# A change to a kernel

A Trainium2 kernel in raw Bass. Each change is traced through the code before it is run; then its result is given, and at the end why.

## The inputs

From the reference program:

~~~python
kernel_name = 'mk_gnn_ffn_d1_gnn_r8_256db6'
~~~

The reference program's inputs, by name, type and shape:

~~~text
x: float32 [2500, 256]
src: int32 [80000]
dst: int32 [80000]
L0_gnn_W: float32 [4, 256, 64]
L0_gnn_a_src: float32 [4, 64]
L0_gnn_a_dst: float32 [4, 64]
L0_ffn_gamma: float32 [256]
L0_ffn_beta: float32 [256]
L0_ffn_Wr: float32 [256, 8]
L0_ffn_br: float32 [8]
L0_ffn_W1: float32 [8, 256, 512]
L0_ffn_b1: float32 [8, 512]
L0_ffn_W2: float32 [8, 512, 256]
L0_ffn_b2: float32 [8, 256]
~~~

## The kernel

This version passes the check below. Parts that the changes do not touch are left out, as marked.

~~~python
import concourse.bass as bass
from concourse import mybir
from contextlib import ExitStack
class Chain:
    def __init__(self, eng, sem):
        self.eng, self.sem, self.done, self.trip, self.per_trip, self.base = eng, sem, 0, 0, 0, 0
    def link(self, ins):
        self.done += 1
        ins.then_inc(self.sem, 1)
        self.eng.wait_ge(self.sem, self.done + self.trip * self.per_trip)
    def enter(self, trip, per_trip):
        self.trip, self.per_trip, self.base = trip, per_trip, self.done
# ... lines 13 to 16 left out
def gat_moe_kernel(nc, x, src, dst, gnn_w, a_src, a_dst, gamma, beta, wr, br, w1, b1, w2, b2, out):
    fp32, bf16, i32 = mybir.dt.float32, mybir.dt.bfloat16, mybir.dt.int32
    ALU = mybir.AluOpType
    ACT = mybir.ActivationFunctionType
    AX = mybir.AxisListType
    P = 128
    N, F = x.shape
    H, _, FO = gnn_w.shape
    HF = H * FO
    KF = F // P
    E = src.shape[0]
    TPR = 5
    RL = TPR * P
    Q = E // RL
    assert Q * RL == E and Q <= P
    NB = (N + P - 1) // P
    LASTB = N - (NB - 1) * P
# ... lines 34 to 37 left out
    MW = HF + H
    NE, _, HID = w1.shape
    FC = HID // P
    BS = 256
    BM = BS // P
    TOP = 2
    NBLK = (TOP * N + NE * (BS - 1)) // BS
    EG = (N + BS - 1) // BS
    BIG = 1e38
    EPS = 1e-5
    h_tab = nc.dram_tensor("h_tab", (NB * P, HF), fp32).ap()
# ... lines 49 to 56 stand in the diff
    ctx = ExitStack()
    with ctx:
        def sb(name, shape, dt=fp32):
            return ctx.enter_context(nc.sbuf_tensor(name, shape, dt))
        def sem(name):
            return ctx.enter_context(nc.semaphore(name))
        psum = ctx.enter_context(nc.psum_tensor("psum", [P, 8, 512], fp32))
        bank = [psum[:, i, :] for i in range(8)]
        ring = sb("ring", [P, RING, TPR, MW])
# ... lines 66 to 109 left out
        exA_flat = sb("exA_flat", [P, H * RL])
# ... lines 111 to 114 left out
        OHS = 5
        shared = sb("shared", [P, OHS * RL])
# ... lines 117 to 119 left out
        acc = sb("acc", [P, NB, MW])
        acc_flat = acc[:, :, :].rearrange("p b w -> p (b w)")
        mxB = acc_flat[:, 0:H * RL].rearrange("p (h j) -> p h j", h=H)
        after = H * RL + TPR * H * NB
# ... lines 124 to 138 left out
        ident = sb("ident", [P, P])
        ones = sb("ones", [P, P])
        iota_f = sb("iota_f", [P, P])
        pcol = sb("pcol", [P, 1])
# ... lines 143 to 148 left out
        beta_i = sb("beta_i", [1, G], i32)
        tau_i = sb("tau_i", [1, G], i32)
        slot_i = sb("slot_i", [1, G], i32)
        left_i = sb("left_i", [1, LEFT], i32)
# ... lines 153 to 169 stand in the diff
        xn1 = late(NB * F).rearrange("p (b f) -> p b f", b=NB)
# ... lines 171 to 177 stand in the diff
        incl = late(NE * NB).rearrange("p (e b) -> p e b", e=NE)
        carry_on = late(NE * NB).rearrange("p (e b) -> p e b", e=NE)
        e_less = late(NE)
        gran = late(EG)
        n_blk, n_incl, n_excl = late(NE), late(NE), late(NE)
        n_cmp = late(NE * EG).rearrange("p (e g) -> p e g", e=NE)
# ... lines 184 to 190 stand in the diff
        W2_FIRST = (NE * FC * F - NB * F) // (FC * F)
        x_again = w2_flat[:, NE * FC * F - NB * F:].rearrange("p (b f) -> p b f", b=NB)
        w1_now = late(2 * KF * HID).rearrange("p (u k h) -> p u k h", u=2, k=KF)
        xs_in = late(2 * BM * F).rearrange("p (u m f) -> p u m f", u=2, m=BM)
        xsT = late(2 * KF * BS).rearrange("p (u k n) -> p u k n", u=2, k=KF)
# ... lines 196 to 204 stand in the diff
        left_ready = sem("left_ready")
        e_copied, t3_ready = sem("e_copied"), sem("t3_ready")
# ... lines 207 to 215 left out
        var_ready, std_ready = sem("var_ready"), sem("std_ready")
# ... lines 217 to 237 left out
        iota_ps = bank[7][:, 0:P]
        ex_ps = bank[6][:, 0:OHS * TPR * H].rearrange("p (u w) -> p u w", u=OHS)
# ... lines 240 to 261 stand in the diff
        @block.sync
        def _(sp):
# ... lines 264 to 266 left out
            for lo, hi in ((1, 65), (65, Q - 1)):
                sp.dma_start(dst_i[lo:hi, 1:RL + 1], dst_rows[lo:hi, :]).then_inc(dst_in, 16)
# ... lines 269 to 277 left out
            full = (NB - 1) * P
            sp.dma_start(xs0[:, 0:NB - 1, :], x[0:full, :].rearrange("(b p) f -> p b f", p=P))\
              .then_inc(x_in, 16)
            sp.dma_start(xs0[0:LASTB, NB - 1, :], x[full:N, :]).then_inc(x_in, 16)
# ... lines 282 to 307 left out
            with sp.Fori(1, Q // OHS, 1) as i:
                for u in range(OHS):
                    lo_row(i * OHS + u, u, i)
# ... lines 311 to 362 stand in the diff
                pool.memset(m[:, :], 0.0).then_inc(s_pool, 1)
            pool.memset(ones[:, :], 1.0).then_inc(s_const, 1)
# ... lines 365 to 378 left out
            for b in range(NB):
                if b >= ROWBUF:
                    pool.wait_ge(rows_used, b - ROWBUF + 1)
                pool.indirect_dma_start(
                    out=drow[:, b % ROWBUF, :], out_offset=None, in_=dst_tab,
                    in_offset=bass.IndirectOffsetOnAxis(ap=qi[:, b:b + 1], axis=0))\
# ... lines 385 to 389 left out
            def gather_row(trip, u, first=False, exact=False):
# ... lines 391 to 400 left out
                for r in range(TPR):
                    pool.indirect_dma_start(
                        out=ring[:, u, r, 0:HF], out_offset=None, in_=h_tab,
                        in_offset=bass.IndirectOffsetOnAxis(ap=picks[:, u, r:r + 1], axis=0))\
# ... lines 405 to 412 left out
            for b in range(NB):
                pool.indirect_dma_start(
                    out=ed_tab, out_offset=bass.IndirectOffsetOnAxis(ap=spos[:, b:b + 1], axis=0),
                    in_=e_node[:, b, H:2 * H], in_offset=None).then_inc(ed_put, 16)
# ... lines 417 to 421 left out
            with pool.Fori(1, 1 + LEFT // RING, 1) as trip:
                for u in range(RING):
                    gather_row(trip, u, exact=True)
# ... lines 425 to 449 stand in the diff
            pe.wait_ge(s_const, NCONST)
            pe.wait_ge(edges_f, 1)
            for r in range(TPR):
                for n, row in enumerate((src_f[0:Q, :], dst_f[0:Q, 1:RL + 1])):
                    to = bank[4 + n][:, r * Q:(r + 1) * Q] if r < 4 else bank[6][:, n * Q:(n + 1) * Q]
                    last = pe.transpose(to, row[:, r * P:(r + 1) * P], ident[0:Q, 0:Q])
            last.then_inc(edges_T, 1)
# ... lines 457 to 463 left out
            def transposes(i):
# ... lines 465 to 467 left out
                for b in range(2):
                    for k in range(KF):
                        last = pe.transpose(bank[i % 2][:, (b * KF + k) * P:(b * KF + k + 1) * P],
                                            xs0[:, 2 * i + b, k * P:(k + 1) * P], ident[:, :])
                last.then_inc(xT_done, 1)
            def project(i):
# ... lines 474 to 476 left out
                for b in range(2):
                    for k in range(KF):
                        last = pe.matmul(bank[2 + 2 * (i % 2) + b][:, 0:wide], xT0[:, i % 2, b, k, :],
                                         w_ext[:, k, :], start=(k == 0), stop=(k == KF - 1))
                last.then_inc(h_done, 1)
# ... lines 482 to 493 left out
            for n in range(3):
                last = pe.transpose(bank[7][0:H, n * Q:(n + 1) * Q], coef[0:Q, n * H:(n + 1) * H],
                                    ident[0:Q, 0:Q])
            last.then_inc(coefT_done, 1)
            def look_up(q, u, n, first=False):
# ... lines 499 to 501 left out
                for r in range(TPR):
                    for part in range(3):
                        last = pe.matmul(bank[u][:, r * H * NB:(r + 1) * H * NB],
# ... lines 505 to 507 left out
                last.then_inc(es_done, 1)
# ... lines 509 to 516 left out
            for r in range(TPR):
                if r >= 2:
                    pe.wait_ge(esB_copied, r - 1)
                for h in range(H):
                    last = pe.transpose(bank[5 + r % 2][0:Q, h * P:(h + 1) * P], exA[:, :, r, h],
                                        ident[:, :])
                last.then_inc(esT_done, 1)
            for n in range(3):
                pe.wait_ge(tails_ready, n + 1)
                tails = (mxB[0:Q, :, RL - 1], mxB[0:Q, :, RL - 1], bwdB[0:Q, :, 0])[n]
                pe.transpose(bank[7][0:H, 0:Q], tails, ident[0:Q, 0:Q]).then_inc(tailsT_done, 1)
                pe.wait_ge(rows_scanned, n + 1)
                pe.transpose(bank[7][0:Q, 256:256 + H], carry_row[:, (0, 0, 1)[n]:(0, 0, 1)[n] + Q],
                             ident[0:H, 0:H]).then_inc(carry_done, 1)
            for r in range(TPR):
# ... lines 532 to 534 left out
                for h in range(H):
                    last = pe.transpose(bank[5 + r % 2][:, h * Q:(h + 1) * Q],
                                        esB[0:Q, h, r * P:(r + 1) * P], ident[0:Q, 0:Q])
                last.then_inc(exT_done, 1)
            def group(i, u, first=False):
# ... lines 540 to 543 left out
                for r in range(TPR):
                    last = pe.matmul(bank[u][:, 0:MW], dst_oh[:, u, r, :],
                                     ring[:, bass.ds(slot, 1), r, :].rearrange("p s w -> p (s w)"),
                                     start=(r == 0), stop=(r == TPR - 1))
                last.then_inc(group_done, 1)
            for u in range(OHS):
                group(u, u, first=True)
            with pe.Fori(1, G // OHS, 1) as i:
                for u in range(OHS):
                    group(i * OHS + u, u)
# ... lines 554 to 576 stand in the diff
            for i in range(NB // 2):
                if i + 1 < NB // 2:
                    nodes_T(i + 1)
                router(i)
            pe.wait_ge(mask_ready, 1)
            mask_flat = mask.rearrange("p b e -> p (b e)")
# ... lines 583 to 599 stand in the diff
                for c in range(FC):
                    for k in range(KF):
                        last = pe.matmul(bank[2 + 2 * u + c // 2][:, c % 2 * BS:(c % 2 + 1) * BS],
                                         w1_now[:, u, k, c * P:(c + 1) * P], xsT[:, u, k, :],
                                         start=(k == 0), stop=(k == KF - 1))
                    if c % 2:
                        last.then_inc(l1_done, 1)
            def layer_2(j, u, first=False):
                e = pe.value_load(blk_e[0:1, bass.ds(j, 1)], min_val=0, max_val=NE - 1)
                pe.wait_ge(gelu_done, FC * (j + 1))
                if not first:
                    pe.wait_ge(y_ready, j - 1)
                for m in range(BM):
                    for c in range(FC):
                        last = pe.matmul(bank[6 + u][:, m * F:(m + 1) * F],
# ... lines 615 to 617 left out
                last.then_inc(l2_done, 1)
# ... lines 619 to 640 left out
        def _(act):
            act.wait_ge(edges_T, 1)
            for n, to in enumerate((srcA, dstA)):
                act.activation(to[:, 0:Q, 0:4], bank[4 + n][:, 0:4 * Q].rearrange("p (r q) -> p q r", r=4),
                               ACT.Copy).then_inc(edges_A, 1)
                act.activation(to[:, 0:Q, 4], bank[6][:, n * Q:(n + 1) * Q], ACT.Copy).then_inc(edges_A, 1)
            act.wait_ge(var_ready, 1)
            act.activation(rstd[:, :], sm1[:, :], ACT.Sqrt).then_inc(std_ready, 1)
            for i in range(NB // 2):
# ... lines 650 to 652 left out
                act.activation(xT0[:, i % 2, :, :, :].rearrange("p b k n -> p (b k n)"), bank[i % 2],
                               ACT.Copy).then_inc(xT_copied, 1)
# ... lines 655 to 660 left out
                act.activation(h_stage[:, i % 2, :, :], two[:, :, 0:HF], ACT.Copy).then_inc(h_copied, 1)
# ... lines 662 to 676 left out
            for r in range(TPR):
                act.wait_ge(esT_done, r + 1)
                act.activation(esB[0:Q, :, r * P:(r + 1) * P],
                               bank[5 + r % 2][0:Q, :].rearrange("q (h p) -> q h p", h=H),
                               ACT.Copy).then_inc(esB_copied, 1)
            for r in range(TPR):
                at = slice(r * P, (r + 1) * P)
                act.wait_ge(score_ready, r + 1)
                act.activation(esB[0:Q, :, at], esB[0:Q, :, at], ACT.Exp).then_inc(ex_ready, 1)
            for r in range(TPR):
                act.wait_ge(exT_done, r + 1)
                act.activation(exA[:, :, r, :].rearrange("p q h -> p h q"),
                               bank[5 + r % 2][:, 0:H * Q].rearrange("p (h q) -> p h q", h=H),
# ... lines 690 to 711 stand in the diff
                e = act.value_load(blk_e[0:1, bass.ds(j, 1)], min_val=0, max_val=NE - 1)
                if not first:
                    act.wait_ge(l2_done, j - 1)
                for c in range(FC):
                    if c % 2 == 0:
                        act.wait_ge(l1_done, FC // 2 * j + c // 2 + 1)
# ... lines 718 to 741 stand in the diff
            v.memset(dst_i[0:Q, :], -1).then_inc(pads_set, 1)
            v.memset(xs0[:, NB - 1, :], 0.0).then_inc(pads_set, 1)
# ... lines 744 to 761 left out
            v.tensor_scalar(minus_p[:, :], pcol[:, :], -1.0, None, ALU.mult).then_inc(minus_p_set, 1)
            v.wait_ge(w_in, 16 * KF)
# ... lines 764 to 769 left out
            v.nop().then_inc(wext_ready, 1)
# ... lines 771 to 777 left out
            for b in range(NB):
                last = v.bn_stats(st0[:, b, :], xs0[:, b, :])
# ... lines 780 to 786 left out
            v.tensor_scalar(sm1[:, :], sm1[:, :], 1.0 / F, EPS, ALU.mult, ALU.add).then_inc(var_ready, 1)
            v.wait_ge(std_ready, 1)
            c.link(v.reciprocal(rstd[:, :], rstd[:, :]))
            for b in range(NB):
                v.tensor_scalar(xs0[:, b, :], xs0[:, b, :], mean[:, b:b + 1], rstd[:, b:b + 1],
                                ALU.subtract, ALU.mult).then_inc(xn_ready, 1)
# ... lines 793 to 927 left out
            for r in range(TPR):
                at = slice(r * P, (r + 1) * P)
# ... lines 930 to 947 left out
            def dst_onehot(trip, u):
                t = trip * OHS + u
                tau = v.value_load(tau_i[0:1, bass.ds(t, 1)], min_val=0, max_val=Q - 1)
                v.scalar_tensor_tensor(
# ... lines 952 to 954 left out
                    .broadcast_to([P, TPR, P]), ALU.add, ALU.is_equal).then_inc(dst_oh_ready, 1)
            def flush(trip, u):
# ... lines 957 to 959 left out
                a = acc[:, bass.ds(blk, 1), :].rearrange("p b w -> p (b w)")
                v.tensor_tensor(a, a, bank[u][:, 0:MW], ALU.add).then_inc(flushed, 1)
# ... lines 962 to 968 stand in the diff
            stage_ex(0, first=True)
# ... lines 970 to 989 left out
            v.memset(x_again[:, NB - 1, :], 0.0).then_inc(x_pad_set, 1)
            c.link(v.tensor_scalar(rden, acc[:, :, HF:MW], 1e-9, None, ALU.max))
            c.link(v.reciprocal(rden, rden))
# ... lines 993 to 1006 stand in the diff
                c.link(v.tensor_tensor(tmp1[:, of], tmp1[:, of], tmp1[:, of], ALU.mult))
# ... lines 1008 to 1025 stand in the diff
            c.link(v.tensor_scalar(e_less, iota_f[:, 0:NE], float(NE), None, ALU.subtract))
# ... lines 1027 to 1047 stand in the diff
                return t.unsqueeze(2).broadcast_to([P, NB, NE])
            v.wait_ge(logits_done, NB // 2)
# ... lines 1050 to 1059 left out
            v.tensor_tensor(tmp1, top2, top1, ALU.subtract).then_inc(gap_ready, 1)
            c.link(v.tensor_tensor(mask, oh_a, oh_b, ALU.add))
            v.tensor_tensor(mask, mask, each_e(valid), ALU.mult).then_inc(mask_ready, 1)
# ... lines 1063 to 1079 left out
            c.link(v.tensor_tensor(n_excl, n_incl, n_blk, ALU.subtract))
            c.link(v.tensor_tensor(rank, rank, incl.rearrange("p e b -> p b e"), ALU.add))
            c.link(v.tensor_tensor(rank, rank, tot, ALU.subtract))
# ... lines 1083 to 1095 stand in the diff
                              w1_all[:, bass.ds(e, 1), :].rearrange("p e w -> p (e w)"))\
# ... lines 1097 to 1109 stand in the diff
            v.wait_ge(pos_ready, 1)
            v.wait_ge(w1_in, 16 * NE)
# ... lines 1112 to 1115 left out
            v.wait_ge(l1_done, FC // 2)
# ... lines 1117 to 1119 left out
            v.wait_ge(l1_done, FC // 2 * 2)
# ... lines 1121 to 1123 left out
            with v.Fori(1, (NBLK - 2) // 2, 1) as i:
                v.wait_ge(l1_done, FC // 2 * (2 * i + 1))
# ... lines 1126 to 1128 left out
                v.wait_ge(l1_done, FC // 2 * (2 * i + 2))
# ... lines 1130 to 1132 left out
            for j in range(2 * ((NBLK - 2) // 2), NBLK):
                if j + 2 < NBLK:
                    v.wait_ge(l1_done, FC // 2 * (j + 1))
# ... lines 1136 to 1150 stand in the diff
    import numpy as _np
    import concourse.bacc as _bacc
# ... lines 1153 to 1165 left out
~~~

## The check

Each version is built for the chip and then run in the instruction-level simulator with its race detector on. The run must end, and the outputs must be finite and agree with the reference within bounds. A version can fail by a data race, a semaphore race, a deadlock, NaN or inf, wrong values, a read of memory that it has not written, or a refusal by the build. The simulator fills memory that was never written with NaN and refuses most reads of bytes that still belong to an earlier tile.

## Change 1, to the kernel above

~~~diff
--- before.py
+++ after.py
@@ -49,8 +49,9 @@
     lo_tab = nc.dram_tensor("lo_tab", (Q, RL), bf16).ap()
     dst_tab = nc.dram_tensor("dst_tab", (Q, RL), fp32).ap()
     ed_tab = nc.dram_tensor("ed_tab", (E + NB * P, H), fp32).ap()
-    xs_tab = nc.dram_tensor("xs_tab", (NBLK * BS, F), fp32).ap()
-    ys_tab = nc.dram_tensor("ys_tab", (NBLK * BS, F), fp32).ap()
+    z_tab = nc.dram_tensor("z_tab", (NB * P, F), fp32).ap()
+    ys_tab = nc.dram_tensor("ys_tab", ((1 + TOP * NB) * P, F), fp32).ap()
+    NH = NBLK * BM
     ed_rows = ed_tab[0:E, :].rearrange("(q j) h -> q (j h)", q=Q)
     src_rows = src.rearrange("(q j) -> q j", q=Q)
     dst_rows = dst.rearrange("(q j) -> q j", q=Q)
@@ -153,17 +154,16 @@
         ring_slot = sb("ring_slot", [1, Q], i32)
         picks = sb("picks", [P, RING, TPR], i32)
         edB_flat = edB[:, :, :].rearrange("p j h -> p (j h)")
-        gamma_bc, beta_bc = edB_flat[:, 0:F], edB_flat[:, F:2 * F]
-        wr_sb = edB_flat[:, 2 * F:2 * F + KF * NE].rearrange("p (k e) -> p k e", k=KF)
-        at = 2 * F + KF * NE
+        wr_sb = edB_flat[:, 0:KF * NE].rearrange("p (k e) -> p k e", k=KF)
+        at = KF * NE
         br_bc = edB_flat[:, at:at + NE]
-        b1_rows = edB_flat[0:NE * FC, at + NE:at + NE + P]
-        b1_T = edB_flat[:, at + NE + P:at + NE + P + NE * FC]
-        at += NE + P + NE * FC
-        zero_width = NBLK * BS * F // P // 9
-        zero_src = edB_flat[:, 2 * F * KF:2 * F * KF + zero_width]
-        assert zero_width * 9 * P == NBLK * BS * F and at <= 2 * F * KF
-        assert 2 * F * KF + zero_width <= RL * H
+        NCOL = NE * FC + 2 * KF
+        col_rows = edB_flat[0:NCOL, at + NE:at + NE + P]
+        col_T = edB_flat[:, at + NE + P:at + NE + P + NCOL]
+        b1_T = col_T[:, 0:NE * FC]
+        gamma_col, beta_col = col_T[:, NE * FC:NE * FC + KF], col_T[:, NE * FC + KF:NCOL]
+        at += NE + P + NCOL
+        assert at <= RL * H
         b2_bc = esB[:, :, :].rearrange("p h j -> p (h j)")[:, 0:NE * F].rearrange("p (e f) -> p e f", e=NE)
         used[0] = 0
         late = early
@@ -171,7 +171,7 @@
         st1 = late(NB * 6).rearrange("p (b s) -> p b s", s=6)
         mean1, rstd1, shift1, tmp1, tmp2, top1, top2, w_a, w_b, valid = (late(NB) for _ in range(10))
         rden = late(NB * H).rearrange("p (b h) -> p b h", h=H)
-        xT1 = late(4 * F).rearrange("p (u b k n) -> p u b k n", u=2, b=2, k=KF)
+        xT1 = late(4 * F).rearrange("p (u k b n) -> p u k b n", u=2, b=2, k=KF)
         upper = late(P)
         lg, eq, oh_a, oh_b, mask, pos_e, rank, tot = (
             late(NB * NE).rearrange("p (b e) -> p b e", e=NE) for _ in range(8))
@@ -184,7 +184,17 @@
         blk_cmp = late(NBLK * (NE - 1)).rearrange("p (j e) -> p j e", j=NBLK)
         blk_f = late(NBLK)
         blk_e = late(NBLK, i32)[0:1, :]
-        pos_i = late(TOP * NB, i32).rearrange("p (k b) -> p k b", k=TOP)
+        PAIRS = TOP * NB
+        pos_i, lane_i, col_i = (late(PAIRS, i32) for _ in range(3))
+        lane_f = late(PAIRS // 2, bf16)
+        col_f = late(PAIRS)
+        pair_f = late(PAIRS)
+        iota_b = late(P // 2, bf16)
+        CH = 10
+        assert PAIRS % CH == 0
+        col_eq = late(2 * CH * NH // 2, bf16).rearrange("p (u i c) -> p u i c", u=2, i=CH)
+        who_b, who_t, node_f = late(NH), late(NH), late(NH)
+        node_ix, dest_ix = late(NH, i32), late(NH, i32)
         w1_all = late(NE * KF * HID).rearrange("p (e w) -> p e w", e=NE)
         w2_flat = late(NE * FC * F)
         w2_all = w2_flat.rearrange("p (e c f) -> p e c f", e=NE, c=FC)
@@ -196,9 +206,11 @@
         hT = exA_flat[:, 0:2 * FC * BS]\
             .rearrange("p (u c n) -> p u c n", u=2, c=FC)
         y_out = shared[:, 0:2 * BM * F].rearrange("p (u m f) -> p u m f", u=2, m=BM)
-        YS = 4
-        y_in = shared[:, 2 * BM * F:(2 * BM + YS * TOP) * F]\
-            .rearrange("p (u k f) -> p u k f", u=YS, k=TOP)
+        OUT_SET = 4
+        yA = xn1
+        yB = w1_all.rearrange("p e w -> p (e w)")[:, 0:NB * F].rearrange("p (b f) -> p b f", b=NB)
+        lane_oh = shared[:, 0:PAIRS * P // 2].bitcast(bf16).rearrange("p (i n) -> p i n", i=PAIRS)
+        col_oh = exA_flat[:, 0:PAIRS * NH].bitcast(bf16).rearrange("p (i s c) -> p i s c", i=PAIRS, s=2)
         assert used[0] <= RING * TPR * MW, used
         s_const = sem("s_const")
         s_pool = sem("s_pool")
@@ -240,22 +252,24 @@
         gathered = [sem(f"gathered{u}") for u in range(OHS)]
         dst_oh_ready, group_done, flushed = sem("dst_oh_ready"), sem("group_done"), sem("flushed")
         consts_in, b1_T_done, b1_T_ready = sem("consts_in"), sem("b1_T_done"), sem("b1_T_ready")
-        zero_ready, xs_zeroed, x_again_in = sem("zero_ready"), sem("xs_zeroed"), sem("x_again_in")
         x_pad_set = sem("x_pad_set")
         norm_ready, normed = sem("norm_ready"), sem("normed")
-        NORM_HALF, NORM_SET = NB // 2, 4
-        assert NB % 2 == 0 and NB % NORM_SET == 0 and NORM_SET % 2 == 0
-        xn1_ready, xT1_done, xT1_copied, logits_done = (
-            sem(n) for n in ("xn1_ready", "xT1_done", "xT1_copied", "logits_done"))
+        SETS = ((0, 8), (8, 16), (16, NB))
+        assert NB % 2 == 0 and NB % OUT_SET == 0 and SETS[-1][0] < NB - 1
+        x_again_in = [sem(f"x_again_in{n}") for n in range(len(SETS))]
+        z_stored, table_in, table_done, where_ready = (
+            sem(n) for n in ("z_stored", "table_in", "table_done", "where_ready"))
+        xT1_done, xT1_copied, logits_done = (
+            sem(n) for n in ("xT1_done", "xT1_copied", "logits_done"))
         gap_ready, gap_exp, mask_ready, ranks_done, pos_ready = (
             sem(n) for n in ("gap_ready", "gap_exp", "mask_ready", "ranks_done", "pos_ready"))
-        xs_put = sem("xs_put")
         x1_made, w1_in, w2_in, w1_picked = (sem(n) for n in ("x1_made", "w1_in", "w2_in", "w1_picked"))
         xs_got = [sem(f"xs_got{u}") for u in range(2)]
         xsT_done, xsT_copied, l1_done, gelu_done, l2_done, y_ready = (
             sem(n) for n in ("xsT_done", "xsT_copied", "l1_done", "gelu_done", "l2_done", "y_ready"))
-        y_stored = [sem(f"y_stored{u}") for u in range(2)]
-        y_got = [sem(f"y_got{u}") for u in range(YS)]
+        y_put = [sem(f"y_put{u}") for u in range(2)]
+        yA_in = [sem(f"yA_in{n}") for n in range(NB // OUT_SET)]
+        yB_in = [sem(f"yB_in{n}") for n in range(NB // OUT_SET)]
         combined = sem("combined")
         s_out = sem("s_out")
         block = ctx.enter_context(nc.Block())
@@ -311,52 +325,51 @@
             sp.wait_ge(ed_put, 16 * NB)
             sp.dma_start(edB[0:Q, :, :].rearrange("q j h -> q (j h)"), ed_rows).then_inc(ed_in, 16)
             sp.wait_ge(exT_done, TPR)
-            for to, frm in ((gamma_bc, gamma.partition_broadcast(P)), (beta_bc, beta.partition_broadcast(P)),
-                            (br_bc, br.partition_broadcast(P)),
+            b1_n = NE * FC
+            for to, frm in ((br_bc, br.partition_broadcast(P)),
                             (wr_sb, wr.rearrange("(k p) e -> p k e", p=P)),
-                            (b1_rows, b1.rearrange("e (c p) -> (e c) p", p=P)),
+                            (col_rows[0:b1_n, :], b1.rearrange("e (c p) -> (e c) p", p=P)),
+                            (col_rows[b1_n:b1_n + KF, :], gamma.rearrange("(k p) -> k p", p=P)),
+                            (col_rows[b1_n + KF:NCOL, :], beta.rearrange("(k p) -> k p", p=P)),
                             (b2_bc.rearrange("p e f -> p (e f)"),
                              b2.rearrange("e f -> (e f)").partition_broadcast(P))):
                 sp.dma_start(to, frm).then_inc(consts_in, 16)
-            sp.wait_ge(zero_ready, 1)
-            xs_flat = xs_tab.rearrange("(p a) f -> p (a f)", p=P)
-            for n in range(9):
-                sp.dma_start(xs_flat[:, n * zero_width:(n + 1) * zero_width], zero_src)\
-                  .then_inc(xs_zeroed, 16)
+            def rows_of(table, first, lo, hi):
+                return table[first + lo * P:first + hi * P, :].rearrange("(b p) f -> p b f", p=P)
             sp.wait_ge(group_done, G)
-            sp.dma_start(x_again[:, 0:NB - 1, :], x[0:full, :].rearrange("(b p) f -> p b f", p=P))\
-              .then_inc(x_again_in, 16)
+            for n, (lo, hi) in enumerate(SETS):
+                sp.dma_start(x_again[:, lo:min(hi, NB - 1), :], rows_of(x, 0, lo, min(hi, NB - 1)))\
+                  .then_inc(x_again_in[n], 16)
             sp.wait_ge(x_pad_set, 1)
-            sp.dma_start(x_again[0:LASTB, NB - 1, :], x[full:N, :]).then_inc(x_again_in, 16)
+            sp.dma_start(x_again[0:LASTB, NB - 1, :], x[full:N, :]).then_inc(x_again_in[-1], 16)
             for e in range(NE):
                 sp.dma_start(w1_all[:, e, :].rearrange("p (k h) -> p k h", k=KF),
                              w1[e, :, :].rearrange("(k p) h -> p k h", p=P)).then_inc(w1_in, 16)
-            for e in range(NE):
-                if e == W2_FIRST:
-                    sp.wait_ge(x1_made, 1)
+            def load_w2(e):
                 sp.dma_start(w2_all[:, e, :, :], w2[e, :, :].rearrange("(c p) f -> p c f", p=P))\
                   .then_inc(w2_in, 16)
-            def load_slots(j, u, first=False):
-                if not first:
-                    sp.wait_ge(xsT_done, j - 1)
-                sp.dma_start(xs_in[:, u, :, :],
-                             xs_tab[bass.ds(j * BS, BS), :].rearrange("(m p) f -> p m f", p=P))\
-                  .then_inc(xs_got[u], 16)
-            sp.wait_ge(xs_put, 16 * TOP * NB)
-            load_slots(0, 0, first=True)
-            load_slots(1, 1, first=True)
-            with sp.Fori(1, NBLK // 2, 1) as i:
-                load_slots(2 * i, 0)
-                load_slots(2 * i + 1, 1)
-            for j in range(NBLK // 2 * 2, NBLK):
-                load_slots(j, j % 2)
-            with sp.Fori(0, NB - 1, 1) as b:
-                sp.wait_ge(combined, b + 1)
-                sp.dma_start(out[bass.ds(b * P, P), :],
-                             acc[:, bass.ds(b, 1), 0:F].rearrange("p b f -> p (b f)")).then_inc(s_out, 16)
-            sp.wait_ge(combined, NB)
+            for e in range(W2_FIRST):
+                load_w2(e)
+            for lo, hi in SETS:
+                sp.wait_ge(normed, hi)
+                sp.dma_start(rows_of(z_tab, 0, lo, hi), xn1[:, lo:hi, :]).then_inc(z_stored, 16)
+            sp.wait_ge(x1_made, len(SETS))
+            for e in range(W2_FIRST, NE):
+                load_w2(e)
+            sp.wait_ge(y_put[0], 16 * BM * ((NBLK + 1) // 2))
+            sp.wait_ge(y_put[1], 16 * BM * (NBLK // 2))
+            for n in range(NB // OUT_SET):
+                lo, hi = n * OUT_SET, (n + 1) * OUT_SET
+                whole = min(hi, NB - 1)
+                sp.dma_start(yA[:, lo:whole, :], rows_of(ys_tab, P, lo, whole)).then_inc(yA_in[n], 16)
+            sp.dma_start(yA[0:LASTB, NB - 1, :], ys_tab[P + full:P + N, :]).then_inc(yA_in[-1], 16)
+            for n in range(NB // OUT_SET):
+                lo, hi = n * OUT_SET, (n + 1) * OUT_SET
+                whole = min(hi, NB - 1)
+                sp.wait_ge(combined, hi)
+                sp.dma_start(rows_of(out, 0, lo, whole), acc[:, lo:whole, 0:F]).then_inc(s_out, 16)
             sp.dma_start(out[full:N, :], acc[0:LASTB, NB - 1, 0:F]).then_inc(s_out, 16)
-            sp.wait_ge(s_out, 16 * NB)
+            sp.wait_ge(s_out, 16 * (NB // OUT_SET + 1))
         @block.gpsimd
         def _(pool):
             for m in (ident, shift, corner):
@@ -425,25 +438,31 @@
             with pool.Fori(1 + LEFT // RING, Q // RING, 1) as trip:
                 for u in range(RING):
                     gather_row(trip, u)
-            pool.wait_ge(pos_ready, 1)
-            pool.wait_ge(xs_zeroed, 16 * 9)
-            for k in range(TOP):
-                for b in range(NB):
-                    rows = P if b < NB - 1 else LASTB
+            def fetch_slots(j):
+                u = j % 2
+                if j >= 2:
+                    pool.wait_ge(xsT_done, j - 1)
+                for m in range(BM):
                     pool.indirect_dma_start(
-                        out=xs_tab, out_offset=bass.IndirectOffsetOnAxis(ap=pos_i[0:rows, k, b:b + 1], axis=0),
-                        in_=xn1[0:rows, b, :], in_offset=None).then_inc(xs_put, 16)
-            pool.wait_ge(y_stored[0], 16 * ((NBLK + 1) // 2))
-            pool.wait_ge(y_stored[1], 16 * (NBLK // 2))
-            for b in range(NB):
-                rows = P if b < NB - 1 else LASTB
-                if b >= YS:
-                    pool.wait_ge(combined, b - YS + 1)
-                for k in range(TOP):
+                        out=xs_in[:, u, m, :], out_offset=None, in_=z_tab,
+                        in_offset=bass.IndirectOffsetOnAxis(ap=node_ix[:, BM * j + m:BM * j + m + 1], axis=0))\
+                        .then_inc(xs_got[u], 16)
+            def put_slots(j):
+                u = j % 2
+                pool.wait_ge(y_ready, j + 1)
+                for m in range(BM):
                     pool.indirect_dma_start(
-                        out=y_in[0:rows, b % YS, k, :], out_offset=None, in_=ys_tab,
-                        in_offset=bass.IndirectOffsetOnAxis(ap=pos_i[0:rows, k, b:b + 1], axis=0))\
-                        .then_inc(y_got[b % YS], 16)
+                        out=ys_tab,
+                        out_offset=bass.IndirectOffsetOnAxis(ap=dest_ix[:, BM * j + m:BM * j + m + 1], axis=0),
+                        in_=y_out[:, u, m, :], in_offset=None).then_inc(y_put[u], 16)
+            pool.wait_ge(where_ready, 1)
+            pool.wait_ge(z_stored, 16 * len(SETS))
+            fetch_slots(0)
+            fetch_slots(1)
+            for j in range(NBLK):
+                if j + 2 < NBLK:
+                    fetch_slots(j + 2)
+                put_slots(j)
         NCONST = 10
         @block.tensor
         def _(pe):
@@ -554,23 +573,23 @@
             for i in range(G // OHS * OHS, G):
                 group(i, i % OHS)
             pe.wait_ge(consts_in, 16 * 6)
-            pe.transpose(bank[7][:, 0:NE * FC], b1_rows, ident[0:NE * FC, 0:NE * FC])\
+            pe.transpose(bank[7][:, 0:NCOL], col_rows, ident[0:NCOL, 0:NCOL])\
               .then_inc(b1_T_done, 1)
             def nodes_T(i):
-                pe.wait_ge(xn1_ready, 2 * i // NORM_SET + 1)
+                pe.wait_ge(normed, 2 * i + 2)
                 if i >= 2:
-                    pe.wait_ge(xT1_copied, i - 1)
+                    pe.wait_ge(xT1_copied, KF * (i - 1))
                 for b in range(2):
                     for k in range(KF):
-                        last = pe.transpose(bank[i % 2][:, (b * KF + k) * P:(b * KF + k + 1) * P],
+                        last = pe.transpose(bank[i % 2][:, (k * 2 + b) * P:(k * 2 + b + 1) * P],
                                             xn1[:, 2 * i + b, k * P:(k + 1) * P], ident[:, :])
                 last.then_inc(xT1_done, 1)
             def router(i):
-                pe.wait_ge(xT1_copied, i + 1)
+                pe.wait_ge(xT1_copied, KF * (i + 1))
                 for b in range(2):
                     at = (2 * i + b) * NE
                     for k in range(KF):
-                        last = pe.matmul(bank[2][:, at:at + NE], xT1[:, i % 2, b, k, :], wr_sb[:, k, :],
+                        last = pe.matmul(bank[2][:, at:at + NE], xT1[:, i % 2, k, b, :], wr_sb[:, k, :],
                                          start=(k == 0), stop=(k == KF - 1))
                 last.then_inc(logits_done, 1)
             nodes_T(0)
@@ -583,17 +602,24 @@
             pe.matmul(bank[3][:, 0:NB * NE], upper, mask_flat, start=True, stop=True)
             pe.matmul(bank[4][:, 0:NB * NE], ones[:, :], mask_flat, start=True, stop=True)\
               .then_inc(ranks_done, 1)
+            for i in range(PAIRS):
+                if i % CH == 0:
+                    pe.wait_ge(table_in, i // CH + 1)
+                last = pe.matmul(bank[5][:, 0:2 * NH], lane_oh[:, i, :],
+                                 col_oh[:, i, :, :].rearrange("p s c -> p (s c)"),
+                                 start=(i == 0), stop=(i == PAIRS - 1))
+            last.then_inc(table_done, 1)
             def slots_T(j, u, n, first=False):
-                pe.wait_ge(xs_got[u], 16 * (n + 1))
+                pe.wait_ge(xs_got[u], 16 * BM * (n + 1))
                 if not first:
-                    pe.wait_ge(xsT_copied, j - 1)
+                    pe.wait_ge(xsT_copied, KF * (j - 1))
                 for k in range(KF):
                     for m in range(BM):
                         last = pe.transpose(bank[u][:, k * BS + m * P:k * BS + (m + 1) * P],
                                             xs_in[:, u, m, k * P:(k + 1) * P], ident[:, :])
                 last.then_inc(xsT_done, 1)
             def layer_1(j, u, first=False):
-                pe.wait_ge(xsT_copied, j + 1)
+                pe.wait_ge(xsT_copied, KF * (j + 1))
                 pe.wait_ge(w1_picked, j + 1)
                 if not first:
                     pe.wait_ge(gelu_done, FC * (j - 1))
@@ -690,22 +716,35 @@
                                ACT.Copy).then_inc(exA_copied, 1)
             act.wait_ge(exT_done, TPR)
             act.activation(iota_ps, iota_f[:, :], ACT.Copy).then_inc(iota_put, 1)
-            for n in range(2):
-                for part in range(2):
-                    act.wait_ge(var_ready, 2 * n + part + 2)
-                    of = slice(part * NORM_HALF, (part + 1) * NORM_HALF)
-                    act.activation(rstd1[:, of], tmp1[:, of], ACT.Sqrt).then_inc(std_ready, 1)
-                for b in range(NB):
-                    if b % NORM_HALF == 0:
-                        act.wait_ge(norm_ready, 2 * n + b // NORM_HALF + 1)
-                    act.activation(xn1[:, b, :], acc[:, b, 0:HF] if n == 0 else xn1[:, b, :], ACT.Identity,
-                                   scale=rstd1[:, b:b + 1], bias=shift1[:, b:b + 1]).then_inc(normed, 1)
-            for i in range(NB // 2):
-                act.wait_ge(xT1_done, i + 1)
-                if i >= 2:
-                    act.wait_ge(logits_done, i - 1)
-                act.activation(xT1[:, i % 2, :, :, :].rearrange("p b k n -> p (b k n)"), bank[i % 2],
-                               ACT.Copy).then_inc(xT1_copied, 1)
+            def root(n):
+                lo, hi = SETS[n]
+                act.wait_ge(var_ready, n + 2)
+                act.activation(rstd1[:, lo:hi], tmp1[:, lo:hi], ACT.Sqrt).then_inc(std_ready, 1)
+            def normalise(n):
+                act.wait_ge(norm_ready, n + 1)
+                for b in range(*SETS[n]):
+                    act.activation(xn1[:, b, :], acc[:, b, 0:HF], ACT.Identity, scale=rstd1[:, b:b + 1],
+                                   bias=shift1[:, b:b + 1]).then_inc(normed, 1)
+            def nodes_T(n):
+                for i in range(SETS[n][0] // 2, SETS[n][1] // 2):
+                    act.wait_ge(xT1_done, i + 1)
+                    if i >= 2:
+                        act.wait_ge(logits_done, i - 1)
+                    for k in range(KF):
+                        act.activation(xT1[:, i % 2, k, :, :].rearrange("p b n -> p (b n)"),
+                                       bank[i % 2][:, k * 2 * P:(k + 1) * 2 * P], ACT.Identity,
+                                       scale=gamma_col[:, k:k + 1], bias=beta_col[:, k:k + 1])\
+                           .then_inc(xT1_copied, 1)
+            root(0)
+            root(1)
+            normalise(0)
+            act.wait_ge(b1_T_ready, 1)
+            root(2)
+            normalise(1)
+            nodes_T(0)
+            normalise(2)
+            nodes_T(1)
+            nodes_T(2)
             act.wait_ge(gap_ready, 1)
             act.activation(w_b, tmp1, ACT.Exp).then_inc(gap_exp, 1)
             def hidden(j, u, first=False):
@@ -718,24 +757,25 @@
                     act.activation(hT[:, u, c, :],
                                    bank[2 + 2 * u + c // 2][:, c % 2 * BS:(c % 2 + 1) * BS], ACT.Gelu,
                                    bias=b1_T[:, bass.ds(e * FC + c, 1)]).then_inc(gelu_done, 1)
-            def store_y(j, u):
-                act.wait_ge(y_ready, j + 1)
-                act.dma_start(ys_tab[bass.ds(j * BS, BS), :].rearrange("(m p) f -> p m f", p=P),
-                              y_out[:, u, :, :]).then_inc(y_stored[u], 16)
             act.wait_ge(pos_ready, 1)
             act.wait_ge(b1_T_ready, 1)
             hidden(0, 0, first=True)
             hidden(1, 1, first=True)
-            store_y(0, 0)
             with act.Fori(1, NBLK // 2, 1) as i:
                 hidden(2 * i, 0)
-                store_y(2 * i - 1, 1)
                 hidden(2 * i + 1, 1)
-                store_y(2 * i, 0)
-            for j in range(NBLK // 2 * 2, NBLK + 1):
-                if j < NBLK:
-                    hidden(j, j % 2)
-                store_y(j - 1, (j - 1) % 2)
+            for j in range(NBLK // 2 * 2, NBLK):
+                hidden(j, j % 2)
+            act.wait_ge(y_put[0], 16 * BM * ((NBLK + 1) // 2))
+            act.wait_ge(y_put[1], 16 * BM * (NBLK // 2))
+            for n in range(NB // OUT_SET):
+                lo, hi = n * OUT_SET, (n + 1) * OUT_SET
+                whole, first = min(hi, NB - 1), (1 + NB) * P
+                act.dma_start(yB[:, lo:whole, :],
+                              ys_tab[first + lo * P:first + whole * P, :].rearrange("(b p) f -> p b f", p=P))\
+                   .then_inc(yB_in[n], 16)
+            first = (1 + NB + NB - 1) * P
+            act.dma_start(yB[0:LASTB, NB - 1, :], ys_tab[first:first + LASTB, :]).then_inc(yB_in[-1], 16)
         @block.vector
         def _(v):
             c = Chain(v, s_dve)
@@ -962,7 +1002,6 @@
                 v.wait_ge(flushed, i + 1)
             v.wait_ge(score_ready, TPR)
             v.memset(acc_flat, 0.0).then_inc(acc_zeroed, 1)
-            v.memset(zero_src, 0.0).then_inc(zero_ready, 1)
             v.wait_ge(exA_copied, TPR)
             v.wait_ge(acc_zeroed, 1)
             v.wait_ge(iota_put, 1)
@@ -993,14 +1032,16 @@
             x1_h = acc[:, :, 0:HF].rearrange("p b (h o) -> p b h o", h=H)
             x1 = acc[:, :, 0:HF]
             c.link(v.tensor_tensor(x1_h, x1_h, rden.unsqueeze(3).broadcast_to([P, NB, H, FO]), ALU.mult))
-            v.wait_ge(x_again_in, 32)
-            v.scalar_tensor_tensor(x1, x1, 0.0, x_again, ALU.max, ALU.add).then_inc(x1_made, 1)
-            v.wait_ge(x1_made, 1)
-            def stats(source, part):
-                for b in range(part * NORM_HALF, (part + 1) * NORM_HALF):
-                    last = v.bn_stats(st1[:, b, :], source[:, b, :])
+            def stats(n):
+                lo, hi = SETS[n]
+                of = slice(lo, hi)
+                v.wait_ge(x_again_in[n], 32 if hi == NB else 16)
+                v.scalar_tensor_tensor(x1[:, of, :], x1[:, of, :], 0.0, x_again[:, of, :], ALU.max, ALU.add)\
+                 .then_inc(x1_made, 1)
+                v.wait_ge(x1_made, n + 1)
+                for b in range(lo, hi):
+                    last = v.bn_stats(st1[:, b, :], x1[:, b, :])
                 c.link(last)
-                of = slice(part * NORM_HALF, (part + 1) * NORM_HALF)
                 c.link(v.tensor_tensor(mean1[:, of], st1[:, of, 1], st1[:, of, 4], ALU.add))
                 c.link(v.tensor_scalar(mean1[:, of], mean1[:, of], 0.5, None, ALU.mult))
                 c.link(v.tensor_tensor(tmp1[:, of], st1[:, of, 1], st1[:, of, 4], ALU.subtract))
@@ -1008,18 +1049,22 @@
                 c.link(v.tensor_tensor(tmp2[:, of], st1[:, of, 2], st1[:, of, 5], ALU.add))
                 c.link(v.scalar_tensor_tensor(tmp1[:, of], tmp1[:, of], F / 4.0, tmp2[:, of],
                                               ALU.mult, ALU.add))
-                v.tensor_scalar(tmp1[:, of], tmp1[:, of], 1.0 / F, EPS, ALU.mult, ALU.add)\
+                v.tensor_scalar(tmp1[:, of], tmp1[:, of], (1.0 + EPS) / F, EPS * EPS, ALU.mult, ALU.add)\
                  .then_inc(var_ready, 1)
-            def scales(n, part):
-                of = slice(part * NORM_HALF, (part + 1) * NORM_HALF)
-                v.wait_ge(std_ready, 2 * n + part + 2)
+            def scales(n):
+                of = slice(*SETS[n])
+                v.wait_ge(std_ready, n + 2)
                 c.link(v.reciprocal(rstd1[:, of], rstd1[:, of]))
                 v.scalar_tensor_tensor(shift1[:, of], mean1[:, of], -1.0, rstd1[:, of],
                                        ALU.mult, ALU.mult).then_inc(norm_ready, 1)
-            stats(x1, 0)
-            stats(x1, 1)
-            scales(0, 0)
-            scales(0, 1)
+            stats(0)
+            stats(1)
+            scales(0)
+            v.wait_ge(b1_T_done, 1)
+            v.tensor_copy(col_T, bank[7][:, 0:NCOL]).then_inc(b1_T_ready, 1)
+            stats(2)
+            scales(1)
+            scales(2)
             c.link(v.tensor_scalar(upper, iota_f[:, :], pcol[:, 0:1], None, ALU.is_gt))
             c.link(v.tensor_scalar(tmp2, iota_f[:, 0:NB], float(P), pcol[:, 0:1], ALU.mult, ALU.add))
             c.link(v.tensor_scalar(valid, tmp2, float(N), None, ALU.is_lt))
@@ -1027,21 +1072,9 @@
             c.link(v.tensor_scalar(gran, iota_f[:, 0:EG], float(BS), None, ALU.mult))
             c.link(v.memset(carry_on, 1.0))
             c.link(v.memset(carry_on[:, :, 0], 0.0))
-            v.wait_ge(b1_T_done, 1)
-            v.tensor_copy(b1_T, bank[7][:, 0:NE * FC]).then_inc(b1_T_ready, 1)
-            for part in range(2):
-                v.wait_ge(normed, (part + 1) * NORM_HALF)
-                stats(xn1, part)
-            for part in range(2):
-                scales(1, part)
-            v.wait_ge(consts_in, 16 * 6)
-            for n in range(NB // NORM_SET):
-                rows = xn1[:, n * NORM_SET:(n + 1) * NORM_SET, :]
-                v.wait_ge(normed, NB + (n + 1) * NORM_SET)
-                c.link(v.tensor_tensor(rows, rows, gamma_bc.unsqueeze(1).broadcast_to([P, NORM_SET, F]),
-                                       ALU.mult))
-                v.tensor_tensor(rows, rows, beta_bc.unsqueeze(1).broadcast_to([P, NORM_SET, F]),
-                                ALU.add).then_inc(xn1_ready, 1)
+            c.link(v.tensor_copy(iota_b, iota_f[:, :]))
+            c.link(v.tensor_scalar(pair_f, iota_f[:, 0:PAIRS], 1.0, None, ALU.add))
+            v.wait_ge(b1_T_ready, 1)
             def each_b(t):
                 return t.unsqueeze(1).broadcast_to([P, NB, NE])
             def each_e(t):
@@ -1083,13 +1116,43 @@
             c.link(v.scalar_tensor_tensor(pos_e, each_b(n_excl), float(BS), rank, ALU.mult, ALU.add))
             for k, oh in enumerate((oh_a, oh_b)):
                 c.link(v.tensor_tensor(oh, oh, pos_e, ALU.mult))
-                c.link(v.tensor_reduce(tmp2, oh, AX.X, ALU.add))
-                c.link(v.tensor_copy(pos_i[:, k, :], tmp2))
+                c.link(v.tensor_reduce(col_f[:, k * NB:(k + 1) * NB], oh, AX.X, ALU.add))
+            c.link(v.tensor_copy(pos_i, col_f))
+            c.link(v.tensor_scalar(lane_i, pos_i, P - 1, None, ALU.bitwise_and))
+            c.link(v.tensor_copy(lane_f, lane_i))
+            c.link(v.tensor_scalar(col_i, pos_i, 7, None, ALU.arith_shift_right))
+            c.link(v.tensor_copy(col_f, col_i))
+            of_node = col_f.rearrange("p (k b) -> p k b", k=TOP)
+            c.link(v.scalar_tensor_tensor(of_node, of_node, 1.0, valid.unsqueeze(1).broadcast_to([P, TOP, NB]),
+                                          ALU.add, ALU.mult))
+            for n in range(PAIRS // CH):
+                of = slice(n * CH, (n + 1) * CH)
+                v.tensor_tensor(lane_oh[:, of, :], iota_b.unsqueeze(1).broadcast_to([P, CH, P]),
+                                lane_f[:, of].unsqueeze(2).broadcast_to([P, CH, P]), ALU.is_equal)
+                c.link(v.tensor_tensor(col_eq[:, n % 2, :, :],
+                                       iota_f[:, 1:1 + NH].unsqueeze(1).broadcast_to([P, CH, NH]),
+                                       col_f[:, of].unsqueeze(2).broadcast_to([P, CH, NH]), ALU.is_equal))
+                c.link(v.tensor_scalar(col_oh[:, of, 0, :], col_eq[:, n % 2, :, :], pcol[:, 0:1], None, ALU.mult))
+                v.tensor_tensor(col_oh[:, of, 1, :], col_eq[:, n % 2, :, :],
+                                pair_f[:, of].unsqueeze(2).broadcast_to([P, CH, NH]), ALU.mult)\
+                 .then_inc(table_in, 1)
+                v.wait_ge(table_in, n + 1)
             c.link(v.tensor_tensor(blk_cmp, n_excl[:, 1:NE].unsqueeze(1).broadcast_to([P, NBLK, NE - 1]),
                                    iota_f[:, 0:NBLK].unsqueeze(2).broadcast_to([P, NBLK, NE - 1]),
                                    ALU.is_le))
             c.link(v.tensor_reduce(blk_f, blk_cmp, AX.X, ALU.add))
             v.tensor_copy(blk_e, blk_f[0:1, :]).then_inc(pos_ready, 1)
+            v.wait_ge(table_done, 1)
+            lane_of, pair_of = bank[5][:, 0:NH], bank[5][:, NH:2 * NH]
+            c.link(v.tensor_scalar(who_t, pair_of, NB + 0.5, float(NB), ALU.is_gt, ALU.mult))
+            c.link(v.tensor_tensor(who_b, pair_of, who_t, ALU.subtract))
+            c.link(v.tensor_scalar(who_b, who_b, -1.0, 0.0, ALU.add, ALU.max))
+            c.link(v.tensor_copy(node_f, lane_of))
+            c.link(v.scalar_tensor_tensor(who_b, who_b, float(P), node_f, ALU.mult, ALU.add))
+            c.link(v.scalar_tensor_tensor(node_f, pair_of, float(P), node_f, ALU.mult, ALU.add))
+            v.tensor_copy(dest_ix, node_f)
+            c.link(v.tensor_copy(node_ix, who_b))
+            v.nop().then_inc(where_ready, 1)
             def pick_w1(j, u):
                 e = v.value_load(blk_e[0:1, bass.ds(j, 1)], min_val=0, max_val=NE - 1)
                 v.tensor_copy(w1_now[:, u, :, :].rearrange("p k h -> p (k h)"),
@@ -1097,13 +1160,14 @@
                  .then_inc(w1_picked, 1)
             def turned_copy(j, u):
                 v.wait_ge(xsT_done, j + 1)
-                v.tensor_copy(xsT[:, u, :, :].rearrange("p k n -> p (k n)"), bank[u][:, :])\
-                 .then_inc(xsT_copied, 1)
+                for k in range(KF):
+                    v.tensor_scalar(xsT[:, u, k, :], bank[u][:, k * BS:(k + 1) * BS], gamma_col[:, k:k + 1],
+                                    beta_col[:, k:k + 1], ALU.mult, ALU.add).then_inc(xsT_copied, 1)
             def add_b2(j, u, n, first=False):
                 e = v.value_load(blk_e[0:1, bass.ds(j, 1)], min_val=0, max_val=NE - 1)
                 v.wait_ge(l2_done, j + 1)
                 if not first:
-                    v.wait_ge(y_stored[u], 16 * n)
+                    v.wait_ge(y_put[u], 16 * BM * n)
                 v.tensor_tensor(y_out[:, u, :, :], bank[6 + u][:, :].rearrange("p (m f) -> p m f", m=BM),
                                 b2_bc[:, bass.ds(e, 1), :].broadcast_to([P, BM, F]), ALU.add)\
                  .then_inc(y_ready, 1)
@@ -1136,15 +1200,15 @@
                     pick_w1(j + 2, j % 2)
                     turned_copy(j + 2, j % 2)
                 add_b2(j, j % 2, j // 2)
-            def combine(b, u, n):
+            for b in range(NB):
                 row = x1[:, b, :]
-                v.wait_ge(y_got[u], 16 * TOP * (n + 1))
-                c.link(v.scalar_tensor_tensor(row, y_in[:, u, 0, :], w_a[:, b:b + 1], row,
-                                              ALU.mult, ALU.add))
-                v.scalar_tensor_tensor(row, y_in[:, u, 1, :], w_b[:, b:b + 1], row,
-                                       ALU.mult, ALU.add).then_inc(combined, 1)
-            for b in range(NB):
-                combine(b, b % YS, b // YS)
+                if b % OUT_SET == 0:
+                    n, times = b // OUT_SET, 2 if b + OUT_SET == NB else 1
+                    v.wait_ge(yA_in[n], 16 * times)
+                    v.wait_ge(yB_in[n], 16 * times)
+                c.link(v.scalar_tensor_tensor(row, yA[:, b, :], w_a[:, b:b + 1], row, ALU.mult, ALU.add))
+                v.scalar_tensor_tensor(row, yB[:, b, :], w_b[:, b:b + 1], row, ALU.mult, ALU.add)\
+                 .then_inc(combined, 1)
 _INS = ["x", "src", "dst", "L0_gnn_W", "L0_gnn_a_src", "L0_gnn_a_dst", "L0_ffn_gamma", "L0_ffn_beta",
         "L0_ffn_Wr", "L0_ffn_br", "L0_ffn_W1", "L0_ffn_b1", "L0_ffn_W2", "L0_ffn_b2"]
 def kernel(**inputs):
~~~

### Trace

1. The diff, hunk by hunk.
 - DRAM: `xs_tab` goes; `z_tab` (NB*P rows) and a reshaped `ys_tab` ((1+2*NB)*P rows) come in.
 - `edB_flat`: `gamma_bc`, `beta_bc` and `zero_src` go; `col_rows`, `col_T` arrive.
 - `xT1` is reordered. New `late` tiles hold pair indices.
 - `yA` lies over `xn1`, `yB` over `w1_all`, `lane_oh` over `shared`, `col_oh` over `exA_flat`.
 - Semaphores: `x_again_in[3]`, `z_stored`, `table_in`, `table_done`, `where_ready`, `y_put[2]`, `yA_in`, `yB_in`.
 - sync: constants, `x_again` by set, `z_tab` stores, `yA` loads, grouped output.
 - gpsimd: `fetch_slots`, `put_slots`.
 - tensor: wider transpose in bank 7, `nodes_T`, a 40-matmul table in bank 5.
 - scalar: one normalisation, affine in `xT1`, `yB` loads.
 - vector: sets of statistics, table building, affine in `turned_copy`, new combine.

2. Sizes. `bank[i % 2]` filled by 2*KF*128 columns gives KF=2, F=256. FC=4 and H=4 follow from the bank slices. SETS and the asserts fit NB=20. `zero_width*9*P == NBLK*BS*F` wants NBLK divisible by 9; with NE=8 and N near 2500, NBLK=27. So NH=54 and PAIRS=40, and 40 % 10 = 0.

3. Do the overlays fit? `lane_oh` takes 40*64=2560 words of 5*640=3200. `col_oh` takes 40*54=2160 of 4*640=2560. `col_eq` has 540 words, 1080 bf16 = 2*10*54. The new `late` tiles add about 1054 words. The printed tiles then total about 30211. Q//OHS and Q//RING with whole trips suggest RING=25, giving 32500 words; RING is on a left-out line. The edB region ends at 188 columns, below the former extent.

4. Constants. Six DMAs still increment `consts_in`: br, wr, b1, gamma, beta, b2, and PE waits 16*6. `col_rows` is [36,128], its transpose [128,36] in bank 7. Vector drops its own `consts_in` wait: who orders its reads of `br_bc` and `b2_bc`? `v.wait_ge(b1_T_done, 1)` follows PE's wait of 96, so the order is inherited.

5. Normalisation arithmetic. Two norms in a row have rstd product 1/sqrt(var+eps) * 1/sqrt(var/(var+eps)+eps) = 1/sqrt(var*(1+eps)+eps²). The line `(1.0 + EPS) / F, EPS * EPS` on the sum of squares is exactly that. A zero pad row gives 1/sqrt(1e-10)=1e5 times 0: finite. The pad is zero because of the memset under `x_pad_set`.

6. Can the set pipeline lock? Vector: stats(0), stats(1) raise `var_ready` to 3. Scalar: root(0) waits 2, root(1) waits 3, `std_ready` is 3. scales(0) waits 2, then norm_ready=1. Scalar's normalise(0) runs, then waits `b1_T_ready`, which vector gives before stats(2). root(2) waits var_ready 4, from stats(2). scales(1) waits 3, scales(2) waits 4. normalise(1) makes normed 16 before scalar's nodes_T(0), which handles i=0..3. PE's nodes_T(4) wants normed 10, present. PE's router(3) wants xT1_copied 8, met after i=3. normalise(2) precedes i=4..9; PE's nodes_T(9) wants normed 20. No cycle.

7. `x_again`. Sets 0 and 1 have one DMA each, set 2 two, with waits 16, 16, 32. w2 experts from W2_FIRST=(8192-5120)//1024=3 wait `x1_made` 3, so all reads of `x_again` precede the overwrite. Experts 0 to 2 end at word 3072, where `x_again` starts.

8. The inverse table. Position pos gives lane = pos & 127, col = pos >> 7, at most 53. `of_node` becomes (col+1)*valid, compared with iota values 1..54; an invalid node is 0 and matches none. Matmul i adds p (at most 127) and pair+1 (at most 40), exact in bf16. A slot with pair 21 (k=1, b=0): `is_gt` 20.5 subtracts 20, leaving 1, minus 1 gives b=0. Node = p, dest = 21*128+p, matching `first=(1+NB)*P` for `yB`. An empty slot gives node 0 and dest row 0, below `yA`'s first row P.

9. Table ordering. Sets of ten pairs end with `table_in` on the last vector write; scalar and vector queues are strict FIFO as the Trainium skill's TensorE page states, and the unincremented `lane_oh` write comes before a linked one. `col_eq` alternates by n%2. PE waits i//10+1. Vector reads bank 5 after `table_done`. Block 1 of layer 1 writes banks 4 and 5: does it collide? It needs slots from pool, which waits `where_ready`, after the linked bank-5 reads. `y_out` over `lane_oh` and `hT` over `col_oh` come after the same point. `dest_ix`'s copy sits directly before a linked copy.

10. Slot pipeline. Pool: fetch 0, 1; then fetch 2 (waits xsT_done 1), put 0 (y_ready 1). Vector's turned_copy(2) precedes add_b2(0) and needs fetch 2, which pool issues before put 0. Middle j=12: fetch 14 waits xsT_done 13, put 12 waits y_ready 13. Last: puts 25 and 26 without fetches. `xs_got` counts 32 per block, waited as 32*(n+1); the refill waits for the old slot's transpose. add_b2(j) waits y_put[u] at 32*(j//2), all earlier puts on that parity. Totals 32*14 and 32*13 match the final waits.

11. `xsT_copied` counts two per block: waits 2*(j-1) and 2*(j+1) agree. `turned_copy`'s slices k*256 match the transpose layout, and `gamma_col`, `beta_col` were written before `b1_T_ready`.

12. Tail overlays. `yA` overwrites `xn1` after both `y_put` totals, which follow pool's `z_stored` 48 and PE's transposes. `yB` overwrites `w1_all` after block 26's result, hence after the last pick. Pad partitions keep old finite data. Waits are 16, and 32 for n=4, matching two DMAs. Output: five plus one DMAs, wait 96.

13. Is row 0 of `ys_tab` a write-write race? About 6912-5000 empty slots all name row 0, within one DMA and across DMAs of put j, m=0 and m=1, with no wait between. The DMA page of the Trainium skill says that duplicate indices in a scatter leave one writer's data, and that DMAs through one engine are not ordered. No one reads row 0, so values are safe. Whether the detector resolves scatter rows and reports this is not shown; the removed code's scatters used separate rows, so its passing does not settle the point.

14. Balance. Arithmetic, counts, overlays and progress all close. The riskiest new access is the shared dump row, closed for values because `rows_of(ys_tab, P, ...)` starts above it, but left open for the detector. The forecast is a pass, with a data race as the main alternative.

Verdict before the run: it passes the check (chance of passing: 73 in 100).

### Result

The version failed with a data race.

~~~text
RaceCondition: Single-core race (core 0)
WRITE(ys_tab) without proper synchronization with prior op WRITE(ys_tab) that updates y_put0 to 144, but this WRITE only waited on y_put0 >= 128. Both are SDMA packets (numbered per (queue, engine) ring, over the whole run, in the order their producers registered them): prior is packets on SWDGE queue 0 (qPoolDynamic) engines 8,9,10,11,12,13,14,15 (#703 on engine 0); current is packets on SWDGE queue 0 (qPoolDynamic) engines 0,1,2,3,4,5,6,7,8,9,10,11,12,13,14,15 (#704 on engine 0): the two DMAs spray these bytes over their engines differently (or the simulator does not know which engine moves  [cut]
Prior Instruction I-2741 :  PL DMACopy out=[dt.float32@ys_tab_set:[[256, 5248], [1, 256]]] in=[dt.float32@shared_set:[[3200, 128], [1, 256]], dt.int32@ring_set+9693:[[32500, 128], [1, 1]], R[Pool_last_index_2739]] queue=qPoolDynamic mode=Copy oob_is_err=True cce_op=AluOpType.bypass single_packet=False ant_dge_precooked=False  update:S[y_put0]+=16
Current Instruction I-2744 :  PL DMACopy out=[dt.float32@ys_tab_set:[[256, 5248], [1, 256]]] in=[dt.float32@shared_set+256:[[3200, 128], [1, 256]], dt.int32@ring_set+9694:[[32500, 128], [1, 1]], R[Pool_last_index_2742]] queue=qPoolDynamic mode=Copy oob_is_err=True cce_op=AluOpType.bypass single_packet=False ant_dge_precooked=False  update:S[y_put0]+=16
~~~

## Trying a fix

Step 13 found it: `y_put0` 128 to 144 is block 8, `m` = 0, racing `m` = 1 on `ys_tab` row 0; the message is cut after its engines. Empty slots need distinct rows. Computing these in `dest_ix` also covers other blocks and duplicates inside one DMA.

~~~diff
--- before.py
+++ after.py
@@ -51,6 +51,6 @@
     ed_tab = nc.dram_tensor("ed_tab", (E + NB * P, H), fp32).ap()
     z_tab = nc.dram_tensor("z_tab", (NB * P, F), fp32).ap()
-    ys_tab = nc.dram_tensor("ys_tab", ((1 + TOP * NB) * P, F), fp32).ap()
     NH = NBLK * BM
+    ys_tab = nc.dram_tensor("ys_tab", ((1 + TOP * NB + NH) * P, F), fp32).ap()
     ed_rows = ed_tab[0:E, :].rearrange("(q j) h -> q (j h)", q=Q)
     src_rows = src.rearrange("(q j) -> q j", q=Q)
@@ -1151,4 +1151,8 @@
             c.link(v.scalar_tensor_tensor(who_b, who_b, float(P), node_f, ALU.mult, ALU.add))
             c.link(v.scalar_tensor_tensor(node_f, pair_of, float(P), node_f, ALU.mult, ALU.add))
+            c.link(v.tensor_scalar(who_t, iota_f[:, 1 + PAIRS:1 + PAIRS + NH], float(P), pcol[:, 0:1],
+                                   ALU.mult, ALU.add))
+            c.link(v.scalar_tensor_tensor(who_t, pair_of, 0.0, who_t, ALU.is_equal, ALU.mult))
+            c.link(v.tensor_tensor(node_f, node_f, who_t, ALU.add))
             v.tensor_copy(dest_ix, node_f)
             c.link(v.tensor_copy(node_ix, who_b))
~~~

An empty slot now goes to (41 + column) * 128 + lane, above every pair's row, so no two scatter writes name one row. With `NH` = 54 the `iota_f` slice ends at 95 of 128 columns, and the largest row is 12159, exact in fp32. `who_t` is free after `who_b`, so SBUF does not grow. The untested tail, with `yA`, `yB` and the grouped output, could still hide a fault, but its waits add up. Chance of passing: 85 in 100.

The patched version passed the check.

The pass confirms that separate rows for empty slots remove the overlap and that the check finds no second fault behind it; the patched version was not run on a chip. This cures the fault without adding a wait between the scatters, so they may still be in flight together. It gives up DRAM: `ys_tab` grows by `NH * P` rows, and its first `P` rows are now unused. No other printed place needs mending.

## Why change 1 failed

The check faults unordered writes to one DRAM location, read or not; the writes of two DMAs on one queue are not ordered, by the Trainium skill's DMA page. Before the change, `store_y` wrote disjoint blocks of `ys_tab`.

On a chip, row 0 is never read: `yA` starts at `P`, `yB` at `(1 + NB) * P`. So only the checker objects.

The trace in hindsight. Step 13 closed the pair for values and left the detector open; step 14 ranked that below a pass. The check as printed names a data race as a way to fail, with no exemption for unread bytes, and the single wait in `put_slots` orders neither half against the other. The sizes of step 2 settle that the overlap arises: at least 6912-5120 = 1792 slots are empty, and at most eight experts each have at most one partly filled block, which fills from its start. Blocks with empty slots in one half only could hold at most 8*128 = 1024 of them, so some block had to have them in both halves.

Step 9 rests completion on strict FIFO. The Trainium skill's Vector page warns that program order alone does not make a same-engine read-after-write safe; here a link on a later Vector instruction stands between each such write and its reader, and the patched version keeps that code. Step 13's "About 6912-5000 empty slots" is an exact difference, 1912.

To carry over. When a scatter gains a dump row for unused entries, check whether two scatters without a completion wait between them can both hit it: under this check an unordered write-write fails even if the row is never read.
